# A change to a kernel

A Trainium2 kernel in raw Bass. Each change is traced through the code before it is run; then its result is given, and at the end why.

## The inputs

From the reference program:

~~~python
kernel_name = 'mk_macaron_d1_jaxref_r4_be4fd2'
~~~

The reference program's inputs, by name, type and shape:

~~~text
L0_attn_x: float32 [2, 4096, 256]
L0_attn_Wq: float32 [256, 256]
L0_attn_Wk: float32 [256, 256]
L0_attn_Wv: float32 [256, 256]
L0_attn_Wb: float32 [256, 4]
L0_attn_conv_q_w: float32 [256, 1, 4]
L0_attn_conv_k_w: float32 [256, 1, 4]
L0_attn_conv_v_w: float32 [256, 1, 4]
L0_attn_rms_w: float32 [64]
L0_attn_Wo: float32 [256, 256]
L0_ffn_gate_w: float32 [256, 8]
L0_ffn_w1: float32 [8, 256, 128]
L0_ffn_w2: float32 [8, 128, 256]
L0_ffn_w3: float32 [8, 256, 128]
~~~

## The kernel

This version passes the check below. Parts that the changes do not touch are left out, as marked.

~~~python
from contextlib import ExitStack
import concourse.bass as bass
from concourse import mybir
ACT = mybir.ActivationFunctionType
ALU = mybir.AluOpType
AX = mybir.AxisListType
F32 = mybir.dt.float32
F32R = mybir.dt.float32r
F16 = mybir.dt.float16
I32 = mybir.dt.int32
B, L, D = 2, 4096, 256
EPS = 1e-5
ROW = 264
NSB = 8
NHB = 2 * NSB
GROUPS = [[[0], [1], [2, 3], [4, 5], [6, 7]],
          [[0, 1], [2, 3], [4, 5], [6], [7]]]
NTM, TM = 16, 39
COST = {
    "z": 0.165, "ab": 0.107, "y": 0.43, "htr": 0.107, "gpm": 0.18, "kqs": 0.32, "tr": 0.1, "sm": 0.11, "pt": 0.07, "otr": 0.16,
    "vtr": 0.165, "wo": 0.58, "tok": 0.055, "lgm": 0.055, "rk": 0.05, "am": 0.035, "m21": 0.055, "ktr": 0.11, "prepp": 0.2,
    "nb": 0.07, "ab2": 0.16, "act": 0.52, "bt": 0.16, "gd": 0.16, "hi": 0.31, "hth": 0.26, "kt": 0.26, "mb": 0.16, "mba": 0.26, "o2": 0.52,
    "oev": 0.48, "oth": 0.48, "prepa": 0.78, "sa": 0.25, "sl": 0.2, "sqs": 0.52, "ssa": 0.26, "t0": 0.57, "yc": 0.48, "xna": 0.49,
    "cv": 0.66, "h": 0.26, "htl": 0.33, "lan": 0.3, "lge": 0.16, "ln": 0.25, "lo": 0.33, "mbv": 0.33, "ms": 0.34, "on": 0.6, "otl": 0.6,
    "pm": 0.33, "prep": 0.4, "r": 0.17, "r2": 0.33, "res": 0.66, "scal": 0.09, "ssv": 0.33, "sv": 0.26, "vt": 0.6,
    "halo": 0.2, "kap": 2.9, "lanz": 0.9, "lop": 0.62, "mbd": 0.7, "rs": 0.96, "rso": 1.6, "zero": 0.3, "const": 0.2,
}
class Sem:
    def __init__(self, handle, name):
        self.handle, self.name, self.count, self.owner, self.times = handle, name, 0, None, {0: 0.0}
    def now(self):
        return (self, self.count)
class Queue:
    moving = 0.0
    def __init__(self, name, cost, late):
        self.late = late
        self.name, self.cost, self.ops, self.reached, self.clock = name, cost, [], {}, 0.0
    def wait(self, *tokens):
        for sem, val in tokens:
            self.clock = max(self.clock, sem.times[val])
            if self.reached.get(sem, 0) < val:
                self.reached[sem] = val
                self.ops.append((None, sem, val))
    def op(self, fn, sem, cost=None, inc=1):
        if inc == 1:
            assert sem.owner in (None, self.name)
            sem.owner = self.name
        self.clock += COST.get(sem.name, self.cost) if cost is None else cost
        sem.count += inc
        sem.times[sem.count] = self.clock + self.late
        self.ops.append((fn, sem, inc))
        return (sem, sem.count)
    def dma(self, fn, sem, hold=0.73, cost=None, lead=0.65, tail=0.95):
        tok = self.op(fn, sem, cost, 16)
        Queue.moving = max(Queue.moving, self.clock + lead) + hold
        sem.times[sem.count] = Queue.moving + tail
        return tok
    def turn(self, fn, sem, hold, cost):
        return self.dma(fn, sem, hold, cost, 0.15)
    def run(self, eng):
        for fn, sem, val in self.ops:
            if fn is None:
                eng.wait_ge(sem.handle, val)
            else:
                ins = fn(eng)
                if sem is not None:
                    ins.then_inc(sem.handle, val)
class Banks:
    def __init__(self):
        self.free, self.kept = [], {}
    def give(self, bank, *read):
        for key, (b, tokens) in self.kept.items():
            if b is bank:
                tokens[key] = read
                del self.kept[key]
                return
        self.free.append((bank, read))
    def keep(self, bank, key, tokens):
        for i, (b, read) in enumerate(self.free):
            if b is bank:
                del self.free[i]
                tokens[key] = read
                return
        self.kept[key] = (bank, tokens)
class Work:
    def __init__(self, tokens, banks):
        self.tokens, self.banks, self.live = tokens, banks, []
    def go(self, strand, slack=0.0):
        self.live.append([strand, slack, next(strand)])
    def found(self, deps):
# ... lines 91 to 105 left out
    def run(self):
        while self.live:
# ... lines 108 to 120 left out
            if best is None:
                raise RuntimeError(f"no step can go on: {[(s[0].__name__, [d for d in s[2][1] if d and isinstance(d[0], str) and d not in self.tokens]) for s in self.live]}")
            _, s, toks = best
            eng = s[2][0]
            eng.wait(*toks)
            try:
                s[2] = s[0].send(self.banks.free.pop(0)[0] if len(s[2]) > 2 else None)
            except StopIteration:
                self.live.remove(s)
class Region:
    def __init__(self, tensor, size):
        self.t, self.size, self.off = tensor, size, 0
    def take(self, shape, dt=F32):
        n = 1
        for s in shape[1:]:
            n *= s
        words = (n * (2 if dt == F16 else 4) + 3) // 4
        words = (words + 7) // 8 * 8
        a = self.t[:, self.off:self.off + words]
        self.off += words
        assert self.off <= self.size, (self.off, self.size)
        if dt != F32:
            a = a.bitcast(dt)
        a = a[:, 0:n]
        if len(shape) > 2:
            names = " ".join(f"a{i}" for i in range(len(shape) - 1))
            a = a.rearrange(f"p ({names}) -> p {names}", **{f"a{i}": s for i, s in enumerate(shape[1:])})
        return a
def halves(group):
    return [h for s in group for h in (2 * s, 2 * s + 1)]
def group_of(ph, h):
    for g, grp in enumerate(GROUPS[ph]):
        if h // 2 in grp:
            return g, halves(grp).index(h)
def macaron(nc, x, Wq, Wk, Wv, Wb, cqw, ckw, cvw, rms_w, Wo, gate_w, w1, w2, w3, out):
    ctx = ExitStack()
    sems = {}
    def S(name):
        if name not in sems:
            sems[name] = Sem(ctx.enter_context(nc.semaphore(name)), name)
        return sems[name]
    dram = lambda name, shape, dt=F32: nc.dram_tensor(name, shape, dt, kind="Internal").ap()
    PE, AC, VE, PO, SP = (
        Queue(n, c, late) for n, c, late in (("pe", 0.1, 0.2), ("act", 0.3, 0.15), ("dve", 0.3, 0.13), ("pool", 1.04, 0.15), ("sp", 0.48, 0)))
    flat2 = lambda a: a.rearrange("p a b -> p (a b)")
    flat3 = lambda a: a.rearrange("p a b c -> p (a b c)")
    x1d, x2d = dram("x1d", [B, L, D]), dram("x2d", [B, L, D])
    XS = [dram(f"xs{i}", [TM * 128, ROW]) for i in range(4)]
    YD = [dram(f"yd{i}", [TM * 128, D]) for i in range(5)]
    w13d = [dram(f"w13d{i}", [128, 4096], F16) for i in range(2)]
    def region(name, words):
        return Region(ctx.enter_context(nc.sbuf_tensor(name, [128, words], F32)), words)
    ZC, ZR, ZX, ZY = region("zc", 6288), region("zr", 7480), region("zx", 23840), region("zy", 15520)
    bank_t = [ctx.enter_context(nc.psum_tensor(f"bk{i}", [128, 512], F32)) for i in range(4)]
    ZB = ctx.enter_context(nc.psum_tensor("zb", [128, 2, 512], F32))
    KQB = ctx.enter_context(nc.psum_tensor("kqb", [128, 512], F32))
    SBK = ctx.enter_context(nc.psum_tensor("sbk", [128, 512], F32))
    banks = Banks()
    kqb_b, sbk_b, zb_b = KQB[:, :], SBK[:, :], [ZB[:, b, :] for b in range(2)]
    for b in [t[:, :] for t in bank_t] + [kqb_b, sbk_b] + zb_b:
        banks.give(b)
    T = {}
    work = Work(T, banks)
    go = work.go
    BANK = True
    ident = ZC.take([128, 128])
    tri16 = ZC.take([128, 128], F16)
    ones16 = ZC.take([128, 128], F16)
    trilp = ZC.take([128, 64])
    bmask = ZC.take([128, 2, 32])
    hsel = ZC.take([128, 2])
    half = ZC.take([128, 2])
    iT = ZC.take([128, 40])
    rev8 = ZC.take([128, 8])
    tri9 = ZC.take([128, 9, 8])
    WA = [ZC.take([128, 2, 3, 256], F16) for _ in range(2)]
    WO = ZC.take([128, 2, 256])
    BW = [ZC.take([128, 2, 4], F16) for _ in range(2)]
    GW = [ZC.take([128, 2, 8], F16) for _ in range(2)]
    cw = ZC.take([128, 3, 2, 4])
    amax, scl, usc = (ZC.take([128, 8]) for _ in range(3))
    am8, ubh = (ZC.take([128, 1]) for _ in range(2))
    amd = ZC.take([128, 8])
    slot = [ZC.take([128, 2, NTM], I32) for _ in range(10)]
    tab = [ZC.take([128, 40], I32) for _ in range(10)]
    ett = [ZC.take([128, 40]) for _ in range(10)]
    xg = [ZC.take([128, 4, 256]) for _ in range(2)]
    zrow = ZC.take([128, ROW])
    rows = ZR.take([128, NTM, ROW])
    rows16 = rows.bitcast(F16)
    xT = [ZR.take([128, 4, 128], F16) for _ in range(4)]
    lg = [ZR.take([128, NTM, 8]) for _ in range(2)]
    RT = {n: ZR.take([128, NTM, 8]) for n in ("d", "oh1", "oh2", "x", "sl", "w")}
    RM = {n: ZR.take([128, NTM]) for n in ("m1", "r", "m2", "sum", "rc")}
    slotf = ZR.take([128, 2, NTM])
    mask = ZR.take([128, NTM + 1, 8], F16)
    cnt_i = ZR.take([128, 8], I32)
    tl8 = ZR.take([128, 8])
    ts9 = ZR.take([128, 9])
    ts9p = ZR.take([128, 9, 8])
    cmp7 = ZR.take([128, TM, 7])
    def norm_buffers(Z):
        return {"st": [Z.take([128, 6]) for _ in range(4)], "mv": [Z.take([128, 4, 2]) for _ in range(2)],
                "ve": [Z.take([128, 4]) for _ in range(2)], "rs": [Z.take([128, 4]) for _ in range(2)],
                "nb": [Z.take([128, 4]) for _ in range(2)], "xn": [Z.take([128, 256]) for _ in range(2)]}
    NB = {"r": norm_buffers(ZR)}
    def expert_buffers(Z):
        eb = {}
        eb["W13"] = [Z.take([128, 2, 8, 256], F16) for _ in range(2)]
        eb["W2"] = Z.take([128, 8, 256])
        eb["xe"] = [Z.take([128, 4, 256], F16) for _ in range(4)]
        eb["sr"] = [Z.take([128, TM, 8]) for _ in range(2)]
        eb["oneh"] = Z.take([128, TM, 8])
# ... lines 234 to 237 left out
        eb["ys"] = [Z.take([128, 4, 256]) for _ in range(2)]
        return eb
    EB = [expert_buffers(ZY)]
    ZY.off = 0
    EB.append(expert_buffers(ZX))
    zx_experts = ZX.off
    ZX.off = 0
    wst = ZX.take([128, 2, 8, 256])
    ast = ZX.take([128, 2, 4, 256])
    gst = ZX.take([128, 2, 8])
    bst = ZX.take([128, 2, 4])
    cwr = ZX.take([128, 3, 2, 4])
    rmc = ZX.take([128, 1])
    iota_i = ZX.take([128, 128], I32)
    iota_f = ZX.take([128, 128])
    onesrow = ZX.take([128, 128])
    ZX.off = 0
    KQ, Vt, PM, epr = ([None] * 4 for _ in range(4))
    def half_block(Z, i):
        KQ[i] = Z.take([128, 2, 2, 4, 2, 64])
        Vt[i] = Z.take([128, 2, 2, 256])
        PM[i] = Z.take([128, 4, 4, 64])
        epr[i] = Z.take([128, 4, 4])
    for i in (0, 1):
        half_block(ZX, i)
    NB["a"] = norm_buffers(ZX)
    xrow = [ZX.take([128, 512], F16) for _ in range(4)]
    xnT = [ZX.take([128, 4, 2, 272], F16) for _ in range(2)]
    tz = [ZX.take([128, 2, 256]) for _ in range(2)]
    sq = [ZX.take([128, 2, 256]) for _ in range(3)]
    Vc = [ZX.take([128, 2, 256]) for _ in range(2)]
    bet, kap, gam = (ZX.take([128, 4, 4]) for _ in range(3))
    ssk = ZX.take([128, 4, 4])
    gp = ZX.take([128, 8, 2, 2])
    gl = ZX.take([128, 32])
    Gd = ZX.take([128, 32, 32])
    Ll = ZX.take([128, 32, 32])
    Ml = ZX.take([128, 32, 32])
    tl = ZX.take([128, 256])
    assert ZX.off >= zx_experts
    Go = [ZX.take([128, 8, 4, 32]) for _ in range(2)]
    off = ZX.off
    Mx = ZX.take([128, 32, 32])
    MT = ZX.take([128, 32, 32])
    AB = ZX.take([128, 4, 32])
    MB = [ZX.take([128, 4, 64]) for _ in range(2)]
    xq = [ZX.t[:, off + 1024 * i:off + 1024 * i + 1024].rearrange("p (n d) -> p n d", n=4) for i in range(2)]
    for i in (2, 3):
        half_block(ZY, i)
    SS = ZY.take([128, 4, 128])
    Rb = [ZY.take([128, 4, 64]) for _ in range(2)]
    mB = ZY.take([128, 4, 128])
    KT = [ZY.take([128, 4, 64]) for _ in range(2)]
    Ot = [ZY.take([128, 2, 256]) for _ in range(2)]
    o2 = ZY.take([128, 2, 256])
    ms = ZY.take([128, 8])
    mse, rso = ([ZY.take([128, 8]) for _ in range(2)] for _ in range(2))
    oT = [ZY.take([128, 4, 128]) for _ in range(2)]
    xres = [ZY.take([128, 2, 256]) for _ in range(4)]
    def const(fn):
        PO.wait(S("const").now())
        return PO.op(fn, S("const"))
    const(lambda e: e.memset(zrow, 0.0))
    T["zrow",] = const(lambda e: e.memset(half[:, 1:2], -0.5))
    const(lambda e: e.memset(half[:, 0:1], 0.5))
    const(lambda e: e.iota(iota_i, [[1, 128]], base=0, channel_multiplier=-1))
    const(lambda e: e.tensor_copy(iota_f, iota_i))
    const(lambda e: e.tensor_scalar(ident, iota_f, 0.0, None, op0=ALU.is_equal))
    T["ident",] = const(lambda e: e.memset(onesrow, 1.0))
    def constants():
        yield PO, [("ident",)]
        const(lambda e: e.tensor_scalar(tri16, iota_f, 0.0, None, op0=ALU.is_gt))
        const(lambda e: e.memset(ones16, 1.0))
        for q in range(2):
            const(lambda e, q=q: e.tensor_scalar(
                trilp[64 * q:64 * q + 64, :], iota_f[64 * q:64 * q + 64, 64 * q:64 * q + 64], 0.0, None, op0=ALU.is_ge))
        const(lambda e: e.iota(iota_i[:, 0:40], [[1, 40]], base=0, channel_multiplier=0))
        const(lambda e: e.tensor_copy(iT, iota_i[:, 0:40]))
        t = const(lambda e: e.tensor_scalar(rev8, iT[:, 0:8], -1.0, 8.0, op0=ALU.mult, op1=ALU.add))
        VE.wait(t)
        T["tri9",] = VE.op(lambda e: e.tensor_tensor(
# ... lines 319 to 323 left out
        for q in range(2):
            T["const",] = const(lambda e, q=q: e.memset(hsel[64 * q:64 * q + 64, q:q + 1], 1.0))
        PO.wait(T["const",])
    def table():
        yield AC, [("zrow",)]
        T["table",] = AC.op(lambda e: e.activation(ubh, half[:, 1:2], ACT.Silu), S("table"))
    def loads():
# ... lines 331 to 353 left out
        for i in (2, 3):
            yield SP, [("o", 8 * i)]
            yield from zero_rows(i, 0, 39)
    def zero_rows(i, t0, t1):
        yield SP, [("zrow",)]
        T["zero", i, t0] = SP.dma(lambda e: e.dma_start(
            XS[i].rearrange("(t p) c -> p t c", p=128)[:, t0:t1, :], zrow.unsqueeze(1).to_broadcast([128, t1 - t0, ROW])), S(f"zero{i}{t0}"), 0.37 * (t1 - t0))
    def vprep(fn, *w):
        VE.wait(S("prep").now(), *w)
        return VE.op(fn, S("prep"))
    def aprep(fn, *w):
        AC.wait(*w)
        return AC.op(fn, S("prepa"))
    def scales(c0, c1):
        n = c1 - c0
        bk = yield PE, [S("prep").now(), ("ident",)], BANK
# ... lines 370 to 382 left out
        vprep(lambda e: e.tensor_scalar(ui, ai, float(10 << 23), None, op0=ALU.subtract))
    def split16(hi, lo, src, col, *w):
        yield AC, [S("prep").now(), *w]
        th = aprep(lambda e: e.activation(hi, src, ACT.Copy, scale=scl[:, col:col + 1]))
        yield VE, [th]
        T["split", col] = vprep(lambda e: e.scalar_tensor_tensor(lo, src, scl[:, col:col + 1], hi, op0=ALU.mult, op1=ALU.subtract))
# ... lines 389 to 401 left out
        for kk in range(2):
# ... lines 403 to 422 left out
    def save():
        eb = EB[0]
        yield SP, [("w13", 0), ("y", 40)]
        for i in range(2):
            T["wsave",] = SP.dma(lambda e, i=i: e.dma_start(w13d[i], flat3(eb["W13"][i])), S("wsave"), 2.9)
    NORM = {"r0": (VE, AC, VE), "r1": (AC, AC, PO), "a": (AC, AC, PO)}
    def norm(tag, n, src, toks, finish):
        nb = NB[tag]
        mv, ve, rs = (nb[k][n % 2] for k in ("mv", "ve", "rs"))
        yield VE, list(toks) + ([T["agg", tag]] if ("agg", tag) in T else [])
        for li in range(4):
            t = VE.op(lambda e, li=li: e.bn_stats(nb["st"][li], src[li]), S("ln"), 0.33)
        yield VE, [t] + ([("nf", tag, n - 2)] if n > 1 else [])
        for li in range(4):
            t = T["agg", tag] = VE.op(lambda e, li=li: e.bn_aggr(mv[:, li, :], nb["st"][li]), S("ln"), 0.1)
        yield VE, [t]
        t = VE.op(lambda e: e.tensor_scalar(ve, mv[:, :, 1], EPS, None, op0=ALU.add), S("ln"), 0.07)
        yield PO, [t, ("zrow",)]
        T["rs", tag, n] = PO.op(lambda e: e.tensor_tensor(rs, ve, half[:, 1:2].to_broadcast([128, 4]), op=ALU.pow), S("rs"))
        yield VE, [("rs", tag, n)]
        T["nb", tag, n] = VE.op(lambda e: e.scalar_tensor_tensor(nb["nb"][n % 2], mv[:, :, 0], -1.0, rs, op0=ALU.mult, op1=ALU.mult), S("nb"))
        for li in range(4):
            go(finish(li))
    def norm_rows(tag, n, li, src, hi, lo, free):
        nb = NB[tag]
        mv, rs = (nb[k][n % 2] for k in ("mv", "rs"))
        i = 4 * n + li
        xn = nb["xn"][i % 2]
        by_x, by_hi, by_lo = NORM[tag if tag == "a" else f"r{n // NHB}"]
        yield by_x, [("rs", tag, n), ("nb", tag, n)] + ([("row", tag, i - 2)] if i > 1 else [])
        if by_x is VE:
            tn = VE.op(lambda e: e.tensor_scalar(xn, src, mv[:, li, 0:1], rs[:, li:li + 1], op0=ALU.subtract, op1=ALU.mult), S("ln"), 0.32)
        else:
            tn = AC.op(lambda e: e.activation(xn, src, ACT.Identity, scale=rs[:, li:li + 1], bias=nb["nb"][n % 2][:, li:li + 1]), S("xna"))
        T.setdefault(("nf_", tag, n), []).append(tn)
        if len(T["nf_", tag, n]) == 4:
            T["nf", tag, n] = tuple(T["nf_", tag, n])
        yield by_hi, [tn] + free
        if by_hi is AC:
            th = AC.op(lambda e: e.activation(hi, xn, ACT.Copy), S("hi"))
        else:
            th = VE.op(lambda e: e.tensor_copy(hi, xn), S("hiv"), 0.2)
        yield by_lo, [th, tn] + free
        if by_lo is VE:
            to = VE.op(lambda e: e.tensor_tensor(lo, xn, hi, op=ALU.subtract), S("lo"))
        else:
            to = PO.op(lambda e: e.tensor_tensor(lo, xn, hi, op=ALU.subtract), S("lop"))
        T["row", tag, i] = (th, to)
    def xq_loads():
        for h in range(NHB):
            yield SP, [("nf", "r", h - 2)] if h > 1 else []
            for b in range(2):
                T["xq", h] = SP.dma(lambda e, h=h, b=b: e.dma_start(
                    xq[h % 2][:, b::2, :], x[b, 256 * h:256 * h + 256, :].rearrange("(j p) d -> p j d", p=128)), S(f"xq{h % 2}"))
    def route_front(ph, h, src, toks):
        n = NHB * ph + h
        g, q = group_of(ph, h)
        gn = 5 * ph + g
        def finish(li):
            i = 4 * (n % 4) + li
            z = (4 * n + li) % 4
            yield from norm_rows("r", n, li, src[li], rows16[:, i, 0:256], rows16[:, i, 256:512], [("scat", n - 4)] if n > 3 else [])
            yield SP, list(T["row", "r", 4 * n + li]) + ([("xT", n - 1)] if n else [])
            T["xTl", n, li] = SP.turn(lambda e: e.dma_start_transpose(xT[z], rows16[:, i, 0:512]), S(f"xT{z}"), 0.45, 1.18)
        yield from norm("r", n, src, toks, finish)
        go(route_logits(n, g, q, gn))
    def route_logits(n, g, q, gn):
        bk = yield PE, [("gate",)] + [("xTl", n, li) for li in range(4)], BANK
        for li in range(4):
            for j, (a, w) in enumerate(((0, 0), (2, 0), (0, 1))):
                for kk in range(2):
                    t = PE.op(lambda e, a=a, w=w, kk=kk, li=li, j=j: e.matmul(
                        bk[:, 8 * li:8 * li + 8], xT[li][:, a + kk, :], GW[w][:, kk, :],
                        start=(j == 0 and kk == 0), stop=(j == 2 and kk == 1)), S("lgm"))
        T["xT", n] = t
        yield VE, [t] + ([("lgf", gn - 2)] if gn > 1 else [])
        T["lg", n] = VE.op(lambda e: e.tensor_scalar(flat2(lg[gn % 2][:, 4 * q:4 * q + 4, :]), bk[:, 0:32], usc[:, 0:1], None, op0=ALU.mult), S("lge"))
        banks.give(bk, T["lg", n])
    def route_fronts():
        for h in range(NHB):
            yield from route_front(0, h, [xq[h % 2][:, li, :] for li in range(4)], [("xq", h)])
        for h in range(NHB):
            yield from route_front(1, h, [xres[(2 * h + li // 2) % 4][:, li % 2, :] for li in range(4)], [("x2", 2 * h), ("x2", 2 * h + 1)])
    def route_tops():
        for ph in range(2):
            for g, grp in enumerate(GROUPS[ph]):
                hs = halves(grp)
                nt = 4 * len(hs)
                n0 = NHB * ph + hs[0]
                r0 = 4 * (n0 % 4)
                NS = 2 * nt + 7
                gi = 5 * ph + g
                yield from route_top(ph, g, gi, nt, n0, r0, NS)
    def route_top(ph, g, gi, nt, n0, r0, NS):
        LG = lg[gi % 2][:, 0:nt, :]
        R = {k: a[:, 0:nt, :] for k, a in RT.items()}
        M = {k: a[:, 0:nt] for k, a in RM.items()}
# ... lines 520 to 528 left out
        tx = v(lambda e: e.tensor_scalar(R["x"], R["x"], 1.0, None, op0=ALU.subtract))
        def silu():
            yield AC, [tx]
            T["sl", gi] = AC.op(lambda e: e.activation(R["sl"], R["x"], ACT.Silu), S("sl"))
# ... lines 533 to 556 left out
        bk = yield PE, [t, ("const",)], BANK
# ... lines 558 to 606 left out
    def scatters():
        for ph in range(2):
            for g, grp in enumerate(GROUPS[ph]):
                gi = 5 * ph + g
                hs = halves(grp)
                NS = 8 * len(hs) + 7
# ... lines 613 to 630 left out
    for ph in range(2):
        for g, grp in enumerate(GROUPS[ph]):
            NS = 16 * len(grp) + 7
# ... lines 634 to 674 left out
    def expert_up(ph):
        eb = EB[ph]
        r0, ld = 8, 0
        for u, (p_, g, t, n, NS) in enumerate(pairs):
# ... lines 679 to 684 left out
                def ld(e, t=t, r0=r0, gi=gi, NS=NS):
                    if not regs:
                        regs.extend(e.alloc_register(f"expert{j}") for j in range(16))
                    m = min(8, NS - t)
                    return e.load(regs[r0:r0 + m], tab[gi][0:1, t:t + m])
# ... lines 690 to 692 left out
            for m in range(n):
                for j, (a, w) in enumerate(((0, 0), (2, 0), (0, 1))):
                    for kk in range(2):
                        def mm(e, m=m, j=j, a=a, w=w, kk=kk, u=u, bk=bk, r=r0 + t % 8 + m):
                            if j == 0 and kk == 0:
                                vals[u][m] = e.snap(regs[r], min_val=0, max_val=7 * 256)
                            wv = eb["W13"][w][:, kk, :, :].rearrange("p e h -> p (e h)")[:, bass.ds(vals[u][m], 256)]
                            return e.matmul(bk[:, 256 * m:256 * m + 256], eb["xe"][u % 4][:, a + kk, 128 * m:128 * m + 128], wv,
                                            start=(j == 0 and kk == 0), stop=(j == 2 and kk == 1))
# ... lines 702 to 705 left out
        _, g, t, n, NS = pairs[u]
# ... lines 707 to 719 left out
    def expert_turn(ph):
        eb = EB[ph]
        for u, (p_, g, t, n, NS) in enumerate(pairs):
            if p_ != ph:
                continue
            bk = yield PE, [("h", u), ("ident",)] + ([("y", u - 2)] if u > 1 else []), BANK
            for m in range(n):
                tt = PE.op(lambda e, m=m, u=u, bk=bk: e.transpose(bk[:, 128 * m:128 * m + 128], eb["hh"][u % 2][:, m, :], ident), S("htr"))
            T["tr", u] = tt
            go(expert_parts(ph, u, n, bk, tt))
    def expert_parts(ph, u, n, bk, tt):
        hT = flat2(EB[ph]["hT"][u % 2])[:, 0:128 * n]
        yield AC, [tt] + ([("y", u - 2)] if u > 1 else [])
        T["hT", u] = AC.op(lambda e: e.activation(hT, bk[:, 0:128 * n], ACT.Copy), S("hth"))
        banks.give(bk, T["hT", u])
# ... lines 735 to 741 left out
                def mm(e, m=m, u=u, bk=bk):
                    wv = eb["W2"].rearrange("p e h -> p (e h)")[:, bass.ds(vals[u][m], 256)]
                    return e.matmul(bk[:, 256 * m:256 * m + 256], eb["hT"][u % 2][:, m, :], wv, start=True, stop=True)
# ... lines 745 to 747 left out
    def expert_out(ph, u, bk, ty):
        _, g, t, n, NS = pairs[u]
# ... lines 750 to 752 left out
        yield AC, [ty] + ([("ysf", k - 2)] if k > 1 else [])
        ty = AC.op(lambda e: e.activation(flat2(ys)[:, 256 * m0:256 * (m0 + n)], bk[:, 0:256 * n], ACT.Copy, scale=0.5), S("yc"))
        banks.give(bk, ty)
        if m0 + n == 4 or t + n == NS:
            t0 = t - m0
            yield SP, [ty] + ([("g", 0, h) for h in halves(GROUPS[0][g])] if ph else [])
            T["ysf", k] = SP.dma(lambda e: e.dma_start(
                YD[g][128 * t0:128 * (t + n), :].rearrange("(n q) d -> q n d", q=128), ys[:, 0:m0 + n, :]), S(f"ys{k % 2}"), 1.46)
            if t + n == NS:
                T["yd", ph, g] = (T["ysf", k], T["ysf", k - 1])
                if u == half_pairs - 1:
                    T["zy",] = tuple(S(n).now() for n in ("ab", "sa", "h", "htr", "hth", "y", "yc", "sv")) + T["yd", ph, g] + (T["wsave",],)
    def gathers(ph, source, sink):
        for h in range(NHB):
            n = NHB * ph + h
            k = n % 2
            g, q = group_of(ph, h)
# ... lines 770 to 772 left out
            if n > 1:
                free = [("xgs", n - 2)] + ([("nf", "a", n - 2)] if n - 2 < NHB else [])
            yield SP, free + ([("x2s", 2 * h), ("x2s", 2 * h + 1)] if ph else [("yd", ph, g)])
            for b in range(2):
# ... lines 777 to 779 left out
            for c in range(2):
                for li in range(4):
                    yield PO, [tx, ("slot", ph, g), ("yd", ph, g), t.get(li)]
                    t[li] = PO.dma(lambda e, li=li, c=c, k=k, gi=gi, q=q, yd=yd: e.indirect_dma_start(
                        xg[k][:, li, :], None, yd, bass.IndirectOffsetOnAxis(ap=slot[gi][:, c, 4 * q + li:4 * q + li + 1], axis=0),
                        compute_op=ALU.add), S(f"g{c}{k}{li}"), 0.37)
                    if c:
                        T["gt", n, li] = t[li]
            T["g", ph, h] = tuple(t.values())
            go(gather_store(n, k, h, sink, tuple(t.values())))
    def gather_store(n, k, h, sink, toks):
        yield SP, toks
        for b in range(2):
            t = SP.dma(lambda e, b=b: e.dma_start(
                sink[b, 256 * h:256 * h + 256, :].rearrange("(j p) d -> p j d", p=128), xg[k][:, b::2, :]), S(f"xs{k}"))
        T["xgs", n] = t
    def slot_free(h):
        return [("zy",)] if h in (2, 3) else []
    def attention_start():
        yield PO, [("wa",), ("const",)]
        T["zx",] = T["wa",]
        for p in range(2):
            T["xnT0",] = PO.op(lambda e, p=p: e.memset(xnT[p][:, :, :, 0:16], 0.0), S("zero"))
        for i, b in enumerate(zb_b):
            banks.keep(b, ("zb", i), T)
    def norms():
        for h in range(NHB):
            p = h % 2
            order = [(b, j) for b in range(2) for j in range(2)]
            def finish(i, h=h, p=p):
                b, j = order[i]
                yield from norm_rows("a", h, i, src[i], xrow[i][:, 0:256], xrow[i][:, 256:512], [("xnTl", h - 1, i)] if h else [])
                yield SP, (list(T["row", "a", 4 * h + i]) + ([("proj", h - 2)] if h > 1 else [])
                           + [("halo", h - 1) if h else ("xnT0",)])
                T["xnTl", h, i] = SP.turn(lambda e: e.dma_start_transpose(
                    xnT[p][:, :, b, 16 + 128 * j:144 + 128 * j], xrow[i]), S(f"xnT{4 * p + i}"), 0.45, 1.18)
            src = [xg[p][:, 2 * j + b, :] for b, j in order]
            yield from norm("a", h, src, [("gt", h, 2 * j + b) for b, j in order] + ([("zx",)] if h == 0 else []), finish)
            if h:
                yield PO, [("xnTl", h - 1, i) for i in range(4)] + ([("proj", h - 2)] if h > 1 else []) + [("xnT0",)]
                T["halo", h] = PO.op(lambda e, p=p: e.tensor_copy(xnT[p][:, :, :, 13:16], xnT[1 - p][:, :, :, 269:272]), S("halo"))
            else:
                T["halo", h] = T["xnT0",]
    def projections():
        n = 0
        for h in range(NHB):
            p = h % 2
            for w, hp in ((0, 0), (0, 1), (1, 0), (1, 1), (2, 0), (2, 1)):
                yield PE, ([("xnTl", h, i) for i in range(4)] + [("halo", h), ("wa",), ("zb", 0), ("zb", 1)]
                           + ([("cv", n - 1)] if n else []))
                for b in range(2):
                    for j, (a, ww) in enumerate(((0, 0), (2, 0), (0, 1))):
                        for kk in range(2):
                            t = PE.op(lambda e, b=b, j=j, a=a, ww=ww, kk=kk, w=w, hp=hp, p=p: e.matmul(
                                ZB[:, b, 0:259], WA[ww][:, kk, w, 128 * hp:128 * hp + 128], xnT[p][:, a + kk, b, 13:272],
                                start=(j == 0 and kk == 0), stop=(j == 2 and kk == 1)), S("z"))
                go(convolve(h, w, hp, n, t))
                n += 1
            go(squares(h, t))
            T["projz", h] = t
    def convolve(h, w, hp, n, t):
        s4 = h % 4
        tb = tz[n % 2]
        yield AC, [t, ("wa",)] + ([("silu", n - 2)] if n > 1 else [("zx",)])
        t = AC.op(lambda e: e.activation(tb, ZB[:, :, 0:256], ACT.Copy, scale=cw[:, w, hp, 0:1]), S("t0"))
        for q in range(1, 4):
            yield VE, [t]
            t = VE.op(lambda e, q=q: e.scalar_tensor_tensor(tb, ZB[:, :, q:q + 256], cw[:, w, hp, q:q + 1], tb, op0=ALU.mult, op1=ALU.add), S("cv"))
        T["cv", n] = t
        if w < 2:
            dst = KQ[s4][:, hp, :, :, w, :]
            i = (2 * w + hp) % 3
            yield AC, [t] + ([("chunk", 4 * (h - 4) + 3)] if h > 3 else slot_free(h))
            t = T["silu", n] = T["kq", h, w, hp] = AC.op(lambda e: e.activation(dst, tb.rearrange("p b (c s) -> p b c s", c=4), ACT.Silu), S("act"))
            before = (h - 1, 2 * w + hp + 3) if 2 * w + hp < 2 and h else (h, 2 * w + hp - 3)
            before = {0: ("ssq", h - 1, 1), 1: ("ssq", h - 1, 0), 2: ("ssq", h - 1, 1), 3: ("ssq", h, 0)}[2 * w + hp]
            yield AC, [t] + ([before] if before[1] >= 0 else [])
            T["sq", h, w, hp] = AC.op(lambda e: e.activation(sq[i].rearrange("p b (c s) -> p b c s", c=4), dst, ACT.Square), S("sqs"))
        else:
            yield AC, [t] + ([("vtr", h - 1)] if h else [])
            T["silu", n] = T["vc", h, hp] = AC.op(lambda e: e.activation(Vc[hp], tb, ACT.Silu), S("act"))
    def squares(h, tz_):
        p, s4 = h % 2, h % 4
        def sums(w, bk):
            for i in range(4):
                b, j = divmod(i, 2)
                for hp in range(2):
                    t = PE.op(lambda e, i=i, b=b, j=j, hp=hp: e.matmul(
                        bk[:, 4 * i + 2 * hp:4 * i + 2 * hp + 2], sq[(2 * w + hp) % 3][:, b, 128 * j:128 * j + 128], hsel, start=True, stop=True), S("tok"))
            return t
        v = lambda fn: VE.op(fn, S("scal"))
        bk = yield PE, [("sq", h, 0, 0), ("sq", h, 0, 1), ("const",)], BANK
        t = T["ssq", h, 0] = sums(0, bk)
        yield VE, [t] + ([("kap", h - 1), ("gam", h - 1)] if h else [])
        t = T["ssk", h] = v(lambda e: e.tensor_copy(ssk, bk[:, 0:16].rearrange("p (i c) -> p i c", c=4)))
        banks.give(bk, t)
        def kappa():
            yield PO, [t] + ([("vt", h - 1)] if h else [])
            T["kap", h] = PO.op(lambda e: e.tensor_tensor(kap, ssk, half[:, 0:1].unsqueeze(1).to_broadcast([128, 4, 4]), op=ALU.pow), S("kap"))
        go(kappa())
        bk2 = yield PE, [("sq", h, 1, 0), ("sq", h, 1, 1)], BANK
        sums(1, bk2)
        for i in range(4):
            b, j = divmod(i, 2)
            for n, (a, ww) in enumerate(((0, 0), (2, 0), (0, 1))):
                for kk in range(2):
                    t2 = PE.op(lambda e, i=i, b=b, j=j, n=n, a=a, ww=ww, kk=kk: e.matmul(
                        bk2[:, 32 + 4 * i:36 + 4 * i], xnT[p][:, a + kk, b, 16 + 128 * j:144 + 128 * j], BW[ww][:, kk, :],
                        start=(n == 0 and kk == 0), stop=(n == 2 and kk == 1)), S("tok"))
        T["ssq", h, 1] = t2
        T["proj", h] = (t2, tz_)
        yield AC, [t2] + ([("gam", h - 1)] if h else [])
        tb = AC.op(lambda e: e.activation(bet, bk2[:, 32:48].rearrange("p (i h) -> p i h", h=4), ACT.Tanh, scale=ubh[:, 0:1]), S("bt"))
        yield VE, [tb] + ([("epf", h - 4)] if h > 3 else slot_free(h))
        T["ep", h] = v(lambda e: e.tensor_scalar(epr[s4], bk2[:, 0:16].rearrange("p (i c) -> p i c", c=4), 64.0 * EPS, None, op0=ALU.mult))
        banks.give(bk2, T["ep", h])
        yield VE, [t] + ([("gam", h - 1)] if h else [])
        t3 = v(lambda e: e.reciprocal(gam, ssk))
        t4 = v(lambda e: e.tensor_scalar(bet, bet, 0.5, 0.5, op0=ALU.mult, op1=ALU.add))
        yield VE, [t3, t4]
        t5 = v(lambda e: e.tensor_tensor(gam, gam, bet, op=ALU.mult))
        yield VE, [t5] + ([("gl", h // 2 - 1)] if h > 1 else [])
        for pp in range(2):
            for q in range(2):
                c0 = 4 * (h % 2) + pp
                t6 = v(lambda e, pp=pp, q=q, c0=c0: e.tensor_copy(
                    gp[64 * q:64 * q + 64, c0:c0 + 3:2, :, :].rearrange("p j b x -> p b j x"),
                    gam[64 * pp:64 * pp + 64, :, q::2].rearrange("p (b j) x -> p b j x", b=2)))
        T["gpk", h] = T["gam", h] = t6
    def products():
        for h in range(NHB):
            s4 = h % 4
            for cc in range(4):
                bk = yield PE, [("kq", h, w, hp) for w in range(2) for hp in range(2)] + products_free(h), BANK
                for u in range(4):
                    b, hp = divmod(u, 2)
                    for q in range(2):
                        r = slice(64 * q, 64 * q + 64)
                        t = PE.op(lambda e, b=b, hp=hp, u=u, r=r, cc=cc, bk=bk, s4=s4: e.matmul(
                            bk[r, 128 * u:128 * u + 128], KQ[s4][r, hp, b, cc, 0, :], flat2(KQ[s4][r, hp, b, cc, :, :]),
                            start=True, stop=True), S("gpm"))
                go(products_out(h, cc, bk, t))
            for b in range(2):
                bk = yield PE, [("vc", h, 0), ("vc", h, 1), ("ident",), ("kap", h)] + ([("r", 4 * (h - 4) + 3)] if h > 3 else slot_free(h)), BANK
                for j in range(2):
                    for hp in range(2):
                        t = PE.op(lambda e, b=b, j=j, hp=hp, bk=bk: e.transpose(
                            bk[:, 256 * j + 128 * hp:256 * j + 128 * hp + 128], Vc[hp][:, b, 128 * j:128 * j + 128], ident), S("vtr"))
                if b:
                    T["vtr", h] = t
                go(values(h, b, bk, t))
    def products_free(h):
        k = h // 2
        return (([("chunk", 4 * (h - 4) + 3)] if h > 3 else slot_free(h)) + ([("gdf", k - 1)] if k else []) + ([("gof", k - 2)] if k > 1 else []))
    def products_out(h, cc, bk, t):
        s4 = h % 4
# ... lines 936 to 950 left out
    def values(h, b, bk, t):
        s4 = h % 4
        yield VE, [t, ("kap", h)] + ([("r", 4 * (h - 4) + 3)] if h > 3 else slot_free(h))
        t = VE.op(lambda e: e.tensor_tensor(
            Vt[s4][:, b, :, :].rearrange("p j (h i) -> p (j h) i", i=64), bk.rearrange("p (x i) -> p x i", i=64),
            kap[:, 2 * b:2 * b + 2, :].rearrange("p j h -> p (j h)").unsqueeze(2).to_broadcast([128, 8, 64]), op=ALU.mult), S("vt"))
        banks.give(bk, t)
        T["vtb", h, b] = t
        if ("vtb", h, 1 - b) in T:
            T["vt", h] = (t, T["vtb", h, 1 - b])
# ... lines 961 to 992 left out
            tmd = T["mbd", G] = PO.op(lambda e, mb=mb, c=c: e.tensor_tensor(
                mb.rearrange("p u (x i) -> p u x i", x=2), MT[:, 4 * c:4 * c + 4, :].unsqueeze(2).to_broadcast([128, 4, 2, 32]),
                bmask.unsqueeze(1).to_broadcast([128, 4, 2, 32]), op=ALU.mult), S("mbd"))
# ... lines 996 to 1032 left out
    def state_start():
        yield PO, [("zy",)]
        PO.op(lambda e: e.memset(SS, 0.0), S("zero"))
        T["ss",] = PO.op(lambda e: e.memset(mB, 0.0), S("zero"))
        banks.keep(kqb_b, ("kqb",), T)
        banks.keep(sbk_b, ("sbk",), T)
# ... lines 1039 to 1087 left out
    def state_copy(G, ts, tq):
        yield AC, [ts, tq]
        for q in range(2):
            r = slice(64 * q, 64 * q + 64)
            T["ssa", G] = AC.op(lambda e, r=r: e.activation(SS[r, :, r], sv_[r], ACT.Copy), S("ssa"))
    def residuals():
        for t in range(4 * NSB):
            z = t % 4
            yield SP, [("xgs", t // 2)] + ([("x2s", t - 4), ("nf", "r", NHB + t // 2 - 2)] if t > 3 else [("zy",)])
            T["xres", t] = SP.dma(lambda e, z=z, t=t: e.dma_start(xres[z], x1d[:, 128 * t:128 * t + 128, :].rearrange("b p d -> p b d")), S(f"xres{z}"))
    def outputs():
        for t in range(4 * NSB):
# ... lines 1100 to 1105 left out
            yield VE, [tt] + ([T["mse", t - 1]] if t else [])
            tm = T["ms", t] = VE.op(lambda e: e.tensor_reduce(ms, o2.rearrange("p b (h i) -> p (b h) i", i=64), AX.X, ALU.add), S("ms"), 0.6)
            yield VE, [tm, ("ep", h)] + ([T["rso", t - 2]] if t > 1 else [])
            tm = T["mse", t] = VE.op(lambda e, oi=oi, s4=s4, j=j: e.scalar_tensor_tensor(
                mse[oi].rearrange("p (b h) -> p b h", b=2), ms.rearrange("p (b h) -> p b h", b=2), 1.0 / 64,
                epr[s4][:, j::2, :], op0=ALU.mult, op1=ALU.add), S("ms"), 0.1)
            if j:
                T["epf", h] = tm
            yield PO, [tm] + ([T["on", t - 2]] if t > 1 else [])
            tr = T["rso", t] = PO.op(lambda e, oi=oi: e.tensor_tensor(rso[oi], mse[oi], half[:, 1:2].to_broadcast([128, 8]), op=ALU.pow), S("rso"))
            yield VE, [tr, tt]
            to = T["on", t] = VE.op(lambda e, ov=ov, oi=oi: e.tensor_tensor(ov, ov, rso[oi].unsqueeze(2).to_broadcast([128, 8, 64]), op=ALU.mult), S("on"))
            bk = yield PE, [to], BANK
            for u in range(4):
                b, hp = divmod(u, 2)
                tt = PE.op(lambda e, u=u, b=b, hp=hp, bk=bk, oi=oi: e.transpose(bk[:, 128 * u:128 * u + 128], Ot[oi][:, b, 128 * hp:128 * hp + 128], ident), S("otr"))
            T["otf", t] = tt
            bv = bk.rearrange("p (u x) -> p u x", u=4)
            yield AC, [tt] + ([T["wo", t - 2]] if t > 1 else [])
            th = AC.op(lambda e, bv=bv, oi=oi: e.activation(oT[oi], bv, ACT.Copy), S("oth"))
            banks.give(bk, th)
            bk = yield PE, [th], BANK
            for b in range(2):
                for hp in range(2):
                    tw = PE.op(lambda e, b=b, hp=hp, bk=bk, oi=oi: e.matmul(
                        bk[:, 256 * b:256 * b + 256], oT[oi][:, 2 * b + hp, :], WO[:, hp, :], start=(hp == 0), stop=(hp == 1)), S("wo"))
            T["wo", t] = tw
            go(add_residual(t, z, bk, tw))
    def add_residual(t, z, bk, tw):
        xv = flat2(xres[z])
        yield VE, [tw, ("xres", t)]
        T["x2", t] = VE.op(lambda e: e.tensor_tensor(xv, bk, xv, op=ALU.add), S("res"))
        banks.give(bk, T["x2", t])
        yield SP, [T["x2", t]]
        T["x2s", t] = SP.dma(lambda e: e.dma_start(x2d[:, 128 * t:128 * t + 128, :].rearrange("b p d -> p b d"), xres[z]), S(f"xst{z}"))
    def attention_end():
        last = 6 * NHB - 1
        yield SP, [("cv", last), ("vt", NHB - 1), ("mt", NSB - 1), ("chunk", 4 * (NHB - 2) - 1), ("r", 4 * (NHB - 2) - 1), ("epf", NHB - 3),
                   ("proj", NHB - 1), ("kap", NHB - 1), ("silu", last), ("wsave",), ("ep", NHB - 1), ("gam", NHB - 1), ("zy",)]
        eb = EB[1]
        for i in range(2):
            SP.dma(lambda e, i=i: e.dma_start(flat3(eb["W13"][i]), w13d[i]), S("wload"), 2.9)
        t = SP.dma(lambda e: e.dma_start(eb["W2"], w2.rearrange("e p d -> p e d")), S("wload"), 2.9)
        T["wload",] = T["w13", 1] = T["w2", 1] = t
        for b in zb_b:
            banks.give(b, T["cv", last])
        G = 8 * NSB - 1
        yield PE, [("o", G), ("ssa", G)]
        banks.give(kqb_b, T["o", G])
        banks.give(sbk_b, T["ssa", G])
    for strand, slack in (
            (table(), 0), (loads(), 0), (xq_loads(), 0), (weights(), 0), (constants(), 0),
            (route_fronts(), 0), (route_tops(), 0), (scatters(), 0),
            (expert_loads(0), 0), (expert_up(0), 0), (expert_turn(0), 0), (expert_down(0), 0),
            (gathers(0, x, x1d), 0), (attention_start(), 0), (norms(), 0), (projections(), 0), (products(), 0), (lanes(), 0),
            (state_start(), 0), (merges(), 0), (keys(), 0), (states(), 0), (residuals(), 0), (outputs(), 0), (attention_end(), 0),
            (expert_loads(1), 0), (expert_up(1), 0), (expert_turn(1), 0), (expert_down(1), 0), (gathers(1, x2d, out), 0)):
        go(strand, slack)
    work.run()
    SP.wait(*[S(f"xst{i}").now() for i in range(4)], *[S(f"xs{i}").now() for i in range(2)])
    with nc.Block() as block:
        @block.sync
        def _(e):
            SP.run(e)
        @block.gpsimd
        def _(e):
            PO.run(e)
        @block.scalar
        def _(e):
            AC.run(e)
        @block.vector
        def _(e):
            VE.run(e)
        @block.tensor
        def _(e):
            PE.run(e)
    ctx.close()
_INS = ['L0_attn_x', 'L0_attn_Wq', 'L0_attn_Wk', 'L0_attn_Wv', 'L0_attn_Wb', 'L0_attn_conv_q_w', 'L0_attn_conv_k_w', 'L0_attn_conv_v_w', 'L0_attn_rms_w', 'L0_attn_Wo', 'L0_ffn_gate_w', 'L0_ffn_w1', 'L0_ffn_w2', 'L0_ffn_w3']
_OUTS = [((2, 4096, 256), 'float32')]
def kernel(**inputs):
    import numpy as _np
    import concourse.bacc as _bacc
    from concourse import mybir as _mybir
    from concourse.bass_utils import run_bass_kernel_spmd as _run
    nc = _bacc.Bacc("TRN2", target_bir_lowering=False, num_devices=1)
    arrays, args = {}, []
    for name in _INS:
# ... lines 1193 to 1196 left out
        args.append(nc.dram_tensor(f"in_{name}_dram", a.shape, _mybir.dt.from_np(a.dtype), kind="ExternalInput").ap())
    for i, (shape, dtype) in enumerate(_OUTS):
        dt = _mybir.dt.from_np(_np.dtype(dtype))
        args.append(nc.dram_tensor(f"out_{i}_dram", shape, dt, kind="ExternalOutput").ap())
    macaron(nc, *args)
    r = _run(nc, [arrays], core_ids=[0])
    got = tuple(r.results[0][f"out_{i}_dram"] for i in range(len(_OUTS)))
    return got[0]
~~~

## The check

Each version is built for the chip and then run in the instruction-level simulator with its race detector on. The run must end, and the outputs must be finite and agree with the reference within bounds. A version can fail by a data race, a semaphore race, a deadlock, NaN or inf, wrong values, a read of memory that it has not written, or a refusal by the build. The simulator fills memory that was never written with NaN and refuses most reads of bytes that still belong to an earlier tile.

## Change 1, to the kernel above

~~~diff
--- before.py
+++ after.py
@@ -17,13 +17,13 @@
           [[0, 1], [2, 3], [4, 5], [6], [7]]]
 NTM, TM = 16, 39
 COST = {
-    "z": 0.165, "ab": 0.107, "y": 0.43, "htr": 0.107, "gpm": 0.18, "kqs": 0.32, "tr": 0.1, "sm": 0.11, "pt": 0.07, "otr": 0.16,
+    "z": 0.28, "ab": 0.107, "y": 0.43, "htr": 0.107, "gpm": 0.18, "kqs": 0.32, "tr": 0.1, "sm": 0.11, "pt": 0.07, "otr": 0.16,
     "vtr": 0.165, "wo": 0.58, "tok": 0.055, "lgm": 0.055, "rk": 0.05, "am": 0.035, "m21": 0.055, "ktr": 0.11, "prepp": 0.2,
     "nb": 0.07, "ab2": 0.16, "act": 0.52, "bt": 0.16, "gd": 0.16, "hi": 0.31, "hth": 0.26, "kt": 0.26, "mb": 0.16, "mba": 0.26, "o2": 0.52,
     "oev": 0.48, "oth": 0.48, "prepa": 0.78, "sa": 0.25, "sl": 0.2, "sqs": 0.52, "ssa": 0.26, "t0": 0.57, "yc": 0.48, "xna": 0.49,
     "cv": 0.66, "h": 0.26, "htl": 0.33, "lan": 0.3, "lge": 0.16, "ln": 0.25, "lo": 0.33, "mbv": 0.33, "ms": 0.34, "on": 0.6, "otl": 0.6,
     "pm": 0.33, "prep": 0.4, "r": 0.17, "r2": 0.33, "res": 0.66, "scal": 0.09, "ssv": 0.33, "sv": 0.26, "vt": 0.6,
-    "halo": 0.2, "kap": 2.9, "lanz": 0.9, "lop": 0.62, "mbd": 0.7, "rs": 0.96, "rso": 1.6, "zero": 0.3, "const": 0.2,
+    "hal": 0.2, "zh": 0.11, "kap": 2.9, "lanz": 0.9, "lop": 0.62, "mbd": 0.7, "rs": 0.96, "rso": 1.6, "zero": 0.3, "const": 0.2,
 }
 class Sem:
     def __init__(self, handle, name):
@@ -170,14 +170,13 @@
     w13d = [dram(f"w13d{i}", [128, 4096], F16) for i in range(2)]
     def region(name, words):
         return Region(ctx.enter_context(nc.sbuf_tensor(name, [128, words], F32)), words)
-    ZC, ZR, ZX, ZY = region("zc", 6288), region("zr", 7480), region("zx", 23840), region("zy", 15520)
-    bank_t = [ctx.enter_context(nc.psum_tensor(f"bk{i}", [128, 512], F32)) for i in range(4)]
-    ZB = ctx.enter_context(nc.psum_tensor("zb", [128, 2, 512], F32))
+    ZC, ZR, ZX, ZY = region("zc", 6288), region("zr", 7480), region("zx", 23920), region("zy", 15520)
+    bank_t = [ctx.enter_context(nc.psum_tensor(f"bk{i}", [128, 512], F32)) for i in range(6)]
     KQB = ctx.enter_context(nc.psum_tensor("kqb", [128, 512], F32))
     SBK = ctx.enter_context(nc.psum_tensor("sbk", [128, 512], F32))
     banks = Banks()
-    kqb_b, sbk_b, zb_b = KQB[:, :], SBK[:, :], [ZB[:, b, :] for b in range(2)]
-    for b in [t[:, :] for t in bank_t] + [kqb_b, sbk_b] + zb_b:
+    kqb_b, sbk_b = KQB[:, :], SBK[:, :]
+    for b in [t[:, :] for t in bank_t] + [kqb_b, sbk_b]:
         banks.give(b)
     T = {}
     work = Work(T, banks)
@@ -261,8 +260,9 @@
     for i in (0, 1):
         half_block(ZX, i)
     NB["a"] = norm_buffers(ZX)
-    xrow = [ZX.take([128, 512], F16) for _ in range(4)]
-    xnT = [ZX.take([128, 4, 2, 272], F16) for _ in range(2)]
+    xrow = [ZX.take([128, 4, 2, 128], F16) for _ in range(2)]
+    xnT = [ZX.take([128, 2, 4, 256], F16) for _ in range(2)]
+    zh, zt, hb = ([ZX.take([128, 6, 2, 3]) for _ in range(2)] for _ in range(3))
     tz = [ZX.take([128, 2, 256]) for _ in range(2)]
     sq = [ZX.take([128, 2, 256]) for _ in range(3)]
     Vc = [ZX.take([128, 2, 256]) for _ in range(2)]
@@ -798,54 +798,66 @@
     def attention_start():
         yield PO, [("wa",), ("const",)]
         T["zx",] = T["wa",]
-        for p in range(2):
-            T["xnT0",] = PO.op(lambda e, p=p: e.memset(xnT[p][:, :, :, 0:16], 0.0), S("zero"))
-        for i, b in enumerate(zb_b):
-            banks.keep(b, ("zb", i), T)
+        T["hb", 0] = PO.op(lambda e: e.memset(hb[0], 0.0), S("zero"))
     def norms():
         for h in range(NHB):
             p = h % 2
             order = [(b, j) for b in range(2) for j in range(2)]
             def finish(i, h=h, p=p):
                 b, j = order[i]
-                yield from norm_rows("a", h, i, src[i], xrow[i][:, 0:256], xrow[i][:, 256:512], [("xnTl", h - 1, i)] if h else [])
-                yield SP, (list(T["row", "a", 4 * h + i]) + ([("proj", h - 2)] if h > 1 else [])
-                           + [("halo", h - 1) if h else ("xnT0",)])
-                T["xnTl", h, i] = SP.turn(lambda e: e.dma_start_transpose(
-                    xnT[p][:, :, b, 16 + 128 * j:144 + 128 * j], xrow[i]), S(f"xnT{4 * p + i}"), 0.45, 1.18)
+                yield from norm_rows("a", h, i, src[i], xrow[b][:, 0:2, j, :], xrow[b][:, 2:4, j, :], [("xnTl", h - 1, b)] if h else [])
+                if ("row", "a", 4 * h + (i ^ 1)) not in T:
+                    return
+                yield SP, list(T["row", "a", 4 * h + i] + T["row", "a", 4 * h + (i ^ 1)]) + ([("proj", h - 2)] if h > 1 else [("zx",)])
+                T["xnTl", h, b] = SP.turn(lambda e: e.dma_start_transpose(
+                    xnT[p][:, b, :, :].rearrange("p a (j s) -> p (a j) s", j=2), flat3(xrow[b])), S(f"xnT{2 * p + b}"), 0.9, 1.25)
             src = [xg[p][:, 2 * j + b, :] for b, j in order]
             yield from norm("a", h, src, [("gt", h, 2 * j + b) for b, j in order] + ([("zx",)] if h == 0 else []), finish)
-            if h:
-                yield PO, [("xnTl", h - 1, i) for i in range(4)] + ([("proj", h - 2)] if h > 1 else []) + [("xnT0",)]
-                T["halo", h] = PO.op(lambda e, p=p: e.tensor_copy(xnT[p][:, :, :, 13:16], xnT[1 - p][:, :, :, 269:272]), S("halo"))
-            else:
-                T["halo", h] = T["xnT0",]
     def projections():
-        n = 0
         for h in range(NHB):
             p = h % 2
             for w, hp in ((0, 0), (0, 1), (1, 0), (1, 1), (2, 0), (2, 1)):
-                yield PE, ([("xnTl", h, i) for i in range(4)] + [("halo", h), ("wa",), ("zb", 0), ("zb", 1)]
-                           + ([("cv", n - 1)] if n else []))
-                for b in range(2):
-                    for j, (a, ww) in enumerate(((0, 0), (2, 0), (0, 1))):
-                        for kk in range(2):
-                            t = PE.op(lambda e, b=b, j=j, a=a, ww=ww, kk=kk, w=w, hp=hp, p=p: e.matmul(
-                                ZB[:, b, 0:259], WA[ww][:, kk, w, 128 * hp:128 * hp + 128], xnT[p][:, a + kk, b, 13:272],
-                                start=(j == 0 and kk == 0), stop=(j == 2 and kk == 1)), S("z"))
-                go(convolve(h, w, hp, n, t))
-                n += 1
+                n = 6 * h + 2 * w + hp
+                bk = yield PE, [("xnTl", h, b) for b in range(2)] + [("hb", h), ("wa",)] + ([("silu", n - 2)] if n > 1 else [("zx",)]), BANK
+                for j, (a, ww) in enumerate(((0, 0), (2, 0), (0, 1))):
+                    for kk in range(2):
+                        t = PE.op(lambda e, j=j, a=a, ww=ww, kk=kk, w=w, hp=hp, p=p, bk=bk: e.matmul(
+                            bk, WA[ww][:, kk, w, 128 * hp:128 * hp + 128], xnT[p][:, :, a + kk, :],
+                            start=(j == 0 and kk == 0), stop=(j == 2 and kk == 1)), S("z"))
+                go(convolve(h, w, hp, n, bk, t))
             go(squares(h, t))
-            T["projz", h] = t
-    def convolve(h, w, hp, n, t):
+            if h + 1 < NHB:
+                go(halo(h))
+    def halo(h):
+        z, zt_, o = zh[h % 2], zt[h % 2], hb[(h + 1) % 2]
+        cq = lambda q, m: cw[:, :, :, q].rearrange("p w k -> p (w k)").unsqueeze(2).unsqueeze(3).to_broadcast([128, 6, 2, m])
+        m = lambda fn: PO.op(fn, S("hal"))
+        yield PO, [("zh", h)] + ([("hbf", h - 1)] if h else [])
+        t = m(lambda e: e.tensor_tensor(o, z, cq(0, 3), op=ALU.mult))
+        for q in (1, 2):
+            yield PO, [t]
+            t = m(lambda e, q=q: e.tensor_tensor(zt_[:, :, :, 0:3 - q], z[:, :, :, q:3], cq(q, 3 - q), op=ALU.mult))
+            yield PO, [t]
+            t = T["hb", h + 1] = m(lambda e, q=q: e.tensor_tensor(o[:, :, :, 0:3 - q], o[:, :, :, 0:3 - q], zt_[:, :, :, 0:3 - q], op=ALU.add))
+    def convolve(h, w, hp, n, bk, t):
         s4 = h % 4
+        n6 = 2 * w + hp
         tb = tz[n % 2]
-        yield AC, [t, ("wa",)] + ([("silu", n - 2)] if n > 1 else [("zx",)])
-        t = AC.op(lambda e: e.activation(tb, ZB[:, :, 0:256], ACT.Copy, scale=cw[:, w, hp, 0:1]), S("t0"))
+        z = bk.rearrange("p (b s) -> p b s", b=2)
+        yield AC, [t, ("wa",), ("hb", h)] + ([("silu", n - 2)] if n > 1 else [("zx",)]) + ([("hb", h - 1)] if h > 1 else [])
+        if h + 1 < NHB:
+            T["zh", h] = AC.op(lambda e: e.activation(zh[h % 2][:, n6, :, :], z[:, :, 253:256], ACT.Copy), S("zh"))
+        th = AC.op(lambda e: e.activation(tb[:, :, 0:3], hb[h % 2][:, n6, :, :], ACT.Copy), S("t0"), 0.11)
+        if n6 == 5:
+            T["hbf", h] = th
+        th = AC.op(lambda e: e.activation(tb[:, :, 3:256], z[:, :, 0:253], ACT.Copy, scale=cw[:, w, hp, 0:1]), S("t0"))
+        t = th
         for q in range(1, 4):
             yield VE, [t]
-            t = VE.op(lambda e, q=q: e.scalar_tensor_tensor(tb, ZB[:, :, q:q + 256], cw[:, w, hp, q:q + 1], tb, op0=ALU.mult, op1=ALU.add), S("cv"))
+            t = VE.op(lambda e, q=q: e.scalar_tensor_tensor(
+                tb[:, :, 3 - q:256], z[:, :, 0:253 + q], cw[:, w, hp, q:q + 1], tb[:, :, 3 - q:256], op0=ALU.mult, op1=ALU.add), S("cv"))
         T["cv", n] = t
+        banks.give(bk, t)
         if w < 2:
             dst = KQ[s4][:, hp, :, :, w, :]
             i = (2 * w + hp) % 3
@@ -884,7 +896,7 @@
             for n, (a, ww) in enumerate(((0, 0), (2, 0), (0, 1))):
                 for kk in range(2):
                     t2 = PE.op(lambda e, i=i, b=b, j=j, n=n, a=a, ww=ww, kk=kk: e.matmul(
-                        bk2[:, 32 + 4 * i:36 + 4 * i], xnT[p][:, a + kk, b, 16 + 128 * j:144 + 128 * j], BW[ww][:, kk, :],
+                        bk2[:, 32 + 4 * i:36 + 4 * i], xnT[p][:, b, a + kk, 128 * j:128 * j + 128], BW[ww][:, kk, :],
                         start=(n == 0 and kk == 0), stop=(n == 2 and kk == 1)), S("tok"))
         T["ssq", h, 1] = t2
         T["proj", h] = (t2, tz_)
@@ -1147,8 +1159,6 @@
             SP.dma(lambda e, i=i: e.dma_start(flat3(eb["W13"][i]), w13d[i]), S("wload"), 2.9)
         t = SP.dma(lambda e: e.dma_start(eb["W2"], w2.rearrange("e p d -> p e d")), S("wload"), 2.9)
         T["wload",] = T["w13", 1] = T["w2", 1] = t
-        for b in zb_b:
-            banks.give(b, T["cv", last])
         G = 8 * NSB - 1
         yield PE, [("o", G), ("ssa", G)]
         banks.give(kqb_b, T["o", G])
~~~

### Trace

1. The diff in order.
   - `COST`: "z" becomes 0.28, "halo" goes, "hal" and "zh" arrive.
   - `zx` grows from 23840 to 23920 words.
   - `ZB` goes. `bank_t` has 6 banks, all in the shared pool, with `KQB` and `SBK`.
   - `xrow` becomes 2 tiles [4,2,128] and `xnT` [2,4,256]. New `zh`, `zt`, `hb` are pairs of [6,2,3].
   - `attention_start` clears `hb[0]` in place of the `xnT` margins.
   - `norms` makes one transpose per batch (two row tiles), and its halo copy is removed.
   - `projections` takes a pool bank per `(w,hp)` and issues six matmuls of 512 columns.
   - A `halo` strand is new on the Pool queue. `convolve` writes `zh`, reads `hb`, and gives its bank back.
   - `squares` uses a new `xnT` index. `attention_end` no longer gives `zb_b`.

2. Space in `zx`, in words. Two half blocks of 2048+1024+1024+16 make 8224; norm buffers 608 give 8832; `xrow` 1024 gives 9856; `xnT` 2048 gives 11904; six 40-word tiles give 12144; `tz` 13168; `sq` 14704; `Vc` 15728; `bet/kap/gam/ssk` 15792; `gp`, `gl` 15856; `Gd/Ll/Ml` 18928; `tl` 19184; `Go` 21232; `Mx`, `MT` 23280; `AB` 23408; `MB` 23920. That equals the size exactly. All regions: 6288+7480+23920+15520 = 53208 words = 212832 bytes. The Trainium skill puts the usable partition at about 208 KiB, so next to nothing remains.

3. Banks. 6+1+1 = 8, the whole PSUM. Can projections starve the pool? `bk` is requested only after `("silu", n - 2)`, so at most two are held, and each returns after the third `cv`, which needs no other bank. After `keep` takes two, six serve everything, and at least four are left for the others, the old number.

4. Transpose layout. `flat3(xrow[b])` is [128,1024], with columns ordered (a, j, s). The destination `p a (j s) -> p (a j) s` is [128,8,128], so block 2a+j lands at a, tokens 128j onward. The matmul reads `xnT[p][:, :, a + kk, :]`, 2 × 256 = 512 columns, one bank. `squares` reads the same layout. The pair guard `("row", "a", 4 * h + (i ^ 1)) not in T` lets only the later row of each batch pass, with both rows' tokens. The reuse of `xrow[b]` waits for `("xnTl", h - 1, b)`. Consistent.

5. Shapes: `hi` is now [128,2,128] against `xn` [128,256], and matmul output [128,512] against [128,2,256]. Element counts agree (256, 512). Whether the builder insists on equal shapes is not printed, so no finding rests on this.

6. Convolution arithmetic. The output at s is the sum over q of cw_q·z[s-3+q]. `tb[:, :, 3:256]` takes z[0:253]; q=1 covers tb[2:256] with z[0:254]; q=3 covers all 256. In `halo`, q=0 uses zh[0:3], q=1 uses zh[1:3] into o[0:2], q=2 uses zh[2:3] into o[0:1]. Right for both batches. `cq` merges strides 8 and 4 into six steps of 4, legal.

7. Who writes `zh` before `halo` reads it? Each of six convolves runs `T["zh", h] = AC.op(lambda e: e.activation(zh[h % 2][:, n6, :, :], ...` and replaces the same key. The reader is `yield PO, [("zh", h)] + ...`, followed by `tensor_tensor(o, z, cq(0, 3), op=ALU.mult)` over all six slots. Does the key mean all six? `go(halo(h))` runs immediately after the matmuls for (2,1) are issued. For h=0 that bank was requested after `("silu", 3)`, so convolves 0 to 3 have set `("zh", 0)`. Convolve 5 was only just added and has not written slot 5. Slot 4 may also be missing.

8. Can the strand be taken at that point? The key is already in `T`, and `Work.run` builds its wait from the tokens that it finds. The choice between ready steps is partly left out, but the `clock` and `times` bookkeeping points to earliest start. `halo` may start at the Pool clock, since its token lies in the past. Convolve 5 must await six matmuls, about 6×0.28+0.2 = 1.88 in that model, and then the Activation queue. Only a Pool queue busy past that time, or another Pool step preferred until then, would delay `halo` enough.

9. Trip h=0 if taken early: the Pool wait is on the "zh" count after n6=3 or 4. The Pool instruction reads zh[0] slots 0 to 5, while Activation later writes slot 5. No wait links them: convolve 5 waits `t`, `wa`, `("hb", 0)` and silu 3, none from `halo(0)`. Engines run independently unless a semaphore orders them, by the Trainium skill. That is an unordered read and write of the same SBUF bytes; in the first two trips the slot was also never written. A middle trip, h=7, has the same shape with slot contents of h=5. The last halo, h=14, likewise.

10. `hbf` differs: it is set only under `if n6 == 5`. Convolve 4's read of `hb` is not ordered before that by name, but Activation would have to issue 5 before 4, while 4's matmuls finish earlier. Unlikely to matter.

11. `hb` as a key: `t = T["hb", h + 1] = m(...)` is set at q=1 and again at q=2, with two yields between. Projections of h+1 on PE, and then convolve on Activation, can resolve the key with the q=1 token. Activation would then copy `hb` while the q=2 add still writes element 0. Another Pool step of 2.9 (`kap`) between them widens the window. This is a second possible race of the same kind.

12. Remaining reuse: convolve h writes `zh[h % 2]`, read by `halo(h-2)`, and waits `("hb", h - 1)`, by then usually final. `hb[0]`'s memset precedes projections through `("hb", 0)`. `attention_end` waits the last `cv` and `silu`, after all `hb` reads. Removed `xnT0` and `zb` waits have no printed readers left.

13. Weighing: layout, space, arithmetic and banks hold. The `zh` key stands for one of six writes while its reader takes all six; over fifteen halves, some `halo` being picked before convolve 5 is very probable. The `hb` key is the less certain repeat. The forecast is an unordered access pair between Pool and Activation on `zh`, flagged by the race detector; a refused read of the unwritten slot 5 would be the next symptom.

Verdict before the run: it fails with a data race (chance of passing: 14 in 100).

### Result

The version failed with a data race.

~~~text
RaceCondition: Single-core race (core 0)
WRITE(zx) without proper synchronization with prior op READ(zx) which is Pool instruction #275, but this WRITE is only synchronized with Pool instructions through #274.
Prior Instruction I-2696 :  PL TensorTensor wait:S[t0]>=23 out=[dt.float32@zx_set+12104:[[23920, 128], [1, 36]]] in=[dt.float32@zx_set+11904:[[23920, 128], [1, 36]], dt.float32@zc_set+2600:[[6288, 128], [4, 6], [0, 2], [0, 3]]] op=AluOpType.mult  update:S[hal]++1
Current Instruction I-5962 : ACT Activation wait:S[act]>=16 out=[dt.float32@zx_set+11934:[[23920, 128], [1, 6]]] in=[dt.float32@bk2_set+253:[[512, 128], [256, 2], [1, 3]], 0, 1, 0] func=ActivationFunctionType.Copy  update:S[zh]++1
~~~

## Trying a fix

Steps 7 and 9 found it: the reader at 11904 is `halo(2)`, its `S[t0]>=23` being `("hbf", 1)`; the writer at 11934 is slot 5 of `zh[0]`. The repair needs six `zh` keys, likewise six `hbf` keys, and `hb` published only after the q=2 add.

~~~diff
--- before.py
+++ after.py
@@ -833,5 +833,5 @@
         cq = lambda q, m: cw[:, :, :, q].rearrange("p w k -> p (w k)").unsqueeze(2).unsqueeze(3).to_broadcast([128, 6, 2, m])
         m = lambda fn: PO.op(fn, S("hal"))
-        yield PO, [("zh", h)] + ([("hbf", h - 1)] if h else [])
+        yield PO, [("zh", h, i) for i in range(6)] + ([("hbf", h - 1, i) for i in range(6)] if h else [])
         t = m(lambda e: e.tensor_tensor(o, z, cq(0, 3), op=ALU.mult))
         for q in (1, 2):
@@ -839,5 +839,6 @@
             t = m(lambda e, q=q: e.tensor_tensor(zt_[:, :, :, 0:3 - q], z[:, :, :, q:3], cq(q, 3 - q), op=ALU.mult))
             yield PO, [t]
-            t = T["hb", h + 1] = m(lambda e, q=q: e.tensor_tensor(o[:, :, :, 0:3 - q], o[:, :, :, 0:3 - q], zt_[:, :, :, 0:3 - q], op=ALU.add))
+            t = m(lambda e, q=q: e.tensor_tensor(o[:, :, :, 0:3 - q], o[:, :, :, 0:3 - q], zt_[:, :, :, 0:3 - q], op=ALU.add))
+        T["hb", h + 1] = t
     def convolve(h, w, hp, n, bk, t):
         s4 = h % 4
@@ -847,8 +848,7 @@
         yield AC, [t, ("wa",), ("hb", h)] + ([("silu", n - 2)] if n > 1 else [("zx",)]) + ([("hb", h - 1)] if h > 1 else [])
         if h + 1 < NHB:
-            T["zh", h] = AC.op(lambda e: e.activation(zh[h % 2][:, n6, :, :], z[:, :, 253:256], ACT.Copy), S("zh"))
+            T["zh", h, n6] = AC.op(lambda e: e.activation(zh[h % 2][:, n6, :, :], z[:, :, 253:256], ACT.Copy), S("zh"))
         th = AC.op(lambda e: e.activation(tb[:, :, 0:3], hb[h % 2][:, n6, :, :], ACT.Copy), S("t0"), 0.11)
-        if n6 == 5:
-            T["hbf", h] = th
+        T["hbf", h, n6] = th
         th = AC.op(lambda e: e.activation(tb[:, :, 3:256], z[:, :, 0:253], ACT.Copy, scale=cw[:, w, hp, 0:1]), S("t0"))
         t = th
~~~

`halo(h)` can start only after all six `zh` copies, and `convolve` of the next half only after the last add, so both reads see finished tiles. Reuse of `zh[h % 2]` then rests on the final `("hb", h - 1)` token. No cycle appears, since no convolve of h waits for `halo(h)`, and no space is added. The changed schedule could expose another race in left-out lines, or a tolerance or layout fault that the early stop hid. Chance of passing: 80 in 100.

The patched version passed the check.

The pass confirms that the patched version ends race-free with right values in the simulator; it was not run on a chip. The patch cures the fault and gives up the early start of `halo`. "likewise six `hbf` keys" overstates the need: the six `zh` copies of h together follow all six `hb` reads of h-1, through the waits on `("silu", n - 2)`, and `halo(h)` now waits for all six copies. No run tested the `hb` or `hbf` hunk alone.

## Why change 1 failed

The rule comes from the code: a wait covers only the token stored under its key when it is resolved, so the reader of a tile filled by six strands needs the tokens of all six writes, or one that is known to follow them all. Before the change the halo copy waited `("xnTl", h - 1, i)` for all four transposes, one key per writer.

A chip would be harmed: the Trainium skill's architecture overview says engines run independently unless a semaphore orders them, so Pool can multiply slot 5 left from h=0 and pass a wrong halo to the next half. That outcome is not run.

The trace in hindsight. The forecast was right. Steps 7 and 9 decided it and hold. Step 8 rested on the left-out `run`; the result settles that `halo` was indeed picked early, with h=2 the reported pair. The unwritten read of step 13, of a slot not yet written in the first two trips, was not shown. Step 11's second fault, `T["hb", h + 1]` stored at q=1 and again at q=2, was not reported by a run and is not in the patched version, which stores it once after the loop. Step 10's `hbf` doubt is also closed there, by per-slot keys and by the six `zh` waits.

To carry over. When a consumer reads a whole tile that several strands fill slice by slice, check that its wait covers every slice's write, by each slice's token or by one that is ordered after them all; a dictionary key overwritten by each writer, or set before the last of several updates, can be resolved too early.
